# A change to a kernel

A Trainium2 kernel in raw Bass. Each change is traced through the code before it is run; then its result is given, and at the end why.

## The inputs

From the reference program:

~~~python
kernel_name = 'mk_seq_postln_d1_jaxref_r8_ddb7d6'
~~~

The reference program's inputs, by name, type and shape:

~~~text
L0_attn_x: float32 [2, 1024, 128]
L0_attn_norm_m_w: float32 [128]
L0_attn_in_proj_w: float32 [512, 128]
L0_attn_conv_w: float32 [256, 1, 4]
L0_attn_conv_b: float32 [256]
L0_attn_x_proj_w: float32 [33, 256]
L0_attn_dt_w: float32 [256, 1]
L0_attn_dt_b: float32 [256]
L0_attn_A_log: float32 [256, 16]
L0_attn_D_skip: float32 [256]
L0_attn_out_proj_w: float32 [128, 256]
L0_attn_norm_attn_w: float32 [128]
L0_attn_q_w: float32 [128, 128]
L0_attn_k_w: float32 [64, 128]
L0_attn_v_w: float32 [64, 128]
L0_attn_o_w: float32 [128, 128]
L0_attn_norm_ffn_w: float32 [128]
L0_attn_gate_w: float32 [341, 128]
L0_attn_up_w: float32 [341, 128]
L0_attn_down_w: float32 [128, 341]
L0_ffn_w1: float32 [128, 512]
L0_ffn_b1: float32 [512]
L0_ffn_w2: float32 [512, 128]
L0_ffn_b2: float32 [128]
~~~

## The kernel

This version passes the check below. Parts that the changes do not touch are left out, as marked.

~~~python
import concourse.bass as bass
from concourse import mybir
from contextlib import ExitStack
BATCH, SEQ, D = 2, 1024, 128
DI, NSTATE, DCONV = 256, 16, 4
HEADS, KV, HD = 4, 2, 32
FFN, MLP = 341, 512
CT = 512
NC = SEQ // CT
NH = DI // 128
NS, DS = 4, 32
NG, DG = NSTATE // NS, DI // DS
QT = SEQ // 128
FM = [128, 128, FFN - 256]
MM = MLP // 128
EPS_RMS, EPS_LN = 1e-6, 1e-5
W_COLS = {"in": 512, "xp": 2 * 33, "nm": 1, "na": 1, "nf": 1, "cb": 2, "dtw": 2, "dtb": 2, "dsk": 2,
          "b1": 4, "alog": 32, "out": 256, "q": 128, "k": 64, "v": 64, "o": 128, "gate": FFN,
          "up": FFN, "down": 384, "w1": 512, "w2": 512}
C_COLS = {"ident": 128, "center": 128, "mean": 128, "selD": 4 * 128, "sum": 32, "mask": 128, "ones": 128,
# ... lines 21 to 30 left out
SIGNALS = {
    "a_ready": 1, "nega_ready": 1, "square_ready": 8, "meansq_ready": 8, "log_ready": 8, "rstd_ready": 8, "xn_ready": 2,
# ... lines 33 to 45 left out
    "rden_ready": 2, "attn_stored": 2,
    "oproj_ready": 2, "h2_ready": 2, "xn3_ready": 2,
    "gateup_ready": 6, "gtanh_ready": 6, "gsilu_ready": 6, "swiglu_ready": 6,
    "down_ready": 2, "h3_ready": 2, "sum_ready": 2, "centered_ready": 2, "ln1_ready": 2, "ln1bias_ready": 2,
# ... lines 50 to 52 left out
def build(nc, x, wts, cst, convw, b2, out):
# ... lines 54 to 57 left out
    with ctx:
# ... lines 59 to 64 left out
        def W(name, a=0, b=None):
            at, n = W_AT[name]
            return w_sb[:, at + a:at + (n if b is None else b)]
        def C(name):
            at, n = C_AT[name]
            return c_sb[:, at:at + n]
# ... lines 71 to 79 left out
        wgate_sb = sb("wgate_sb", [128, FFN])
        wup_sb = sb("wup_sb", [128, FFN])
        wdown_sb = sb("wdown_sb", [128, 3, D])
# ... lines 83 to 89 left out
        x_sb = sb("x_sb", [128, SEQ])
        rstd_sb = sb("rstd_sb", [128, NC, CT])
        xn_sb = sb("xn_sb", [128, DCONV - 1 + SEQ])
        xs_sb = sb("xs_sb", [128, NC, NH, CT])
        zs_sb = sb("zs_sb", [128, NC, NH, CT])
        bc_sb = sb("bc_sb", [128, NC, CT], bf16)
        selbc_sb = sb("selbc_sb", [128, 32, 32], bf16)
        dt_sb = sb("dt_sb", [128, NC, NH, CT])
        e_sb = sb("e_sb", [128, NC, NH, CT])
        l_sb = sb("l_sb", [128, NC, NH, CT])
        delta_sb = sb("delta_sb", [128, NC, NH, CT])
        du_sb = sb("du_sb", [128, NC, NH, CT])
        brep_sb = sb("brep_sb", [128, NC, NG, CT])
        crep_sb = sb("crep_sb", [128, NC, NG, CT])
# ... lines 104 to 110 left out
        v_sb, th_sb = drive_sb, state_sb[:, 0:4, :]
# ... lines 112 to 116 left out
        h1_sb = zs_sb[:, 0, :, :].rearrange("p a t -> p (a t)")
        xn2_sb = e_sb[:, 0, :, :].rearrange("p a t -> p (a t)")
        attn_sb = l_sb[:, 1, :, :].rearrange("p a t -> p (a t)")
# ... lines 120 to 122 left out
        rest_sb = drive_sb[:, :, :].rearrange("p (c w) t -> p c w t", c=NC)
# ... lines 124 to 132 left out
        negmax_sb = sb("negmax_sb", [128, QT * HEADS])
        maxpart_sb = sb("maxpart_sb", [128, NC, 16, 2], bf16)
        rden_sb = rstd_sb
        h2_sb = du_sb[:, 0, :, :].rearrange("p a t -> p (a t)")
        swi_sb = brep_sb[:, :, 0:3, :]
        s_sb = delta_sb[:, 0, :, :]
        ln1_sb = delta_sb[:, 1, :, :]
        gelu_sb = crep_sb
        stats_sb = sb("stats_sb", [128, QT, 6])
        mv_sb = sb("mv_sb", [128, QT, 2])
        lv_sb = sb("lv_sb", [128, QT])
        spare_sb = sb("spare_sb", [128, 1])
        rs2_sb = sb("rs2_sb", [128, QT])
        ps = ctx.enter_context(nc.psum_tensor("ps", [128, 8 * CT], fp32))
        def bank(k, a=0, b=CT, rows=slice(0, 128)):
            return ps[rows, k * CT + a:k * CT + b]
        DU_BANK = [2, 6]
        XPROJ_BANK = [4, 6]
        B_BANK, C_BANK = [2, 0, 6, 6], [4, 4, 6, 6]
# ... lines 152 to 159 stand in the diff
        x_loaded = sem("x_loaded")
        out_free = sem("out_free")
        setup_dve = sem("setup_dve")
        setup_pool = sem("setup_pool")
        S = {name: sem(name) for name in SIGNALS}
        def twice(tile):
            return tile.rearrange("p (w t) -> p w t", w=1).to_broadcast([128, 2, CT])
        def turns(b):
            return lambda name, k: b * SIGNALS[name] + k
        def stack_target(u):
            c, m, pair = stack_unit(u)
            at = slice(c * CT, (c + 1) * CT)
            return kstack[0:96, m, :, at] if pair == 0 else qstack[0:96, m, 2 * pair - 2:2 * pair, at]
        block = ctx.enter_context(nc.Block())
        N_SETUP_DVE = 3
        @block.sync
        def _(sp):
            sp.dma_start(x_sb[:, :], x[:, 0:SEQ]).then_inc(x_loaded, 16)
            sp.dma_start(c_sb[:, :], cst).then_inc(consts_loaded, 16)
# ... lines 179 to 183 left out
            for b in range(BATCH):
                n = (b + 1) % BATCH
                sp.wait_ge(S["sum_ready"], NC * (b + 1))
                sp.dma_start(x_sb[:, :], x[:, n * SEQ:(n + 1) * SEQ]).then_inc(x_loaded, 16)
# ... lines 188 to 191 left out
        def _(pool):
# ... lines 193 to 196 left out
            nc.gpsimd.tensor_scalar(wbc_sb[:, :, :, :],
                                    W("xp").rearrange("p (h n) -> p h n", h=NH)[:, :, 0:32]
                                    .rearrange("p h (a n) -> p h a n", a=1).to_broadcast([128, NH, 3, 32]),
                                    0.5, 1.0, ALU.mult, ALU.mult)
            for h in range(NH):
                nc.gpsimd.tensor_scalar(wdt_sb[:, h, :], W("xp", 33 * h + 32, 33 * h + 33).to_broadcast([128, 128]),
                                        0.5, 1.0, ALU.mult, ALU.mult)
            nc.gpsimd.tensor_scalar(dskh_sb[:, :], W("dsk"), 0.5, 1.0, ALU.mult, ALU.mult)
            pool.wait_ge(consts_loaded, 16)
            for n, scale in ((0, 0.5), (1, 1.0)):
                last = nc.gpsimd.tensor_scalar(selbc_sb[:, 16 * n:16 * n + 16, :],
                                               C("sum")[:, 16 * n:16 * n + 16].rearrange("p (n a) -> p n a", a=1)
                                               .to_broadcast([128, 16, 32]), scale, 1.0, ALU.mult, ALU.mult)
            last.then_inc(setup_pool, 1)
            pool.wait_ge(rest_loaded, 16)
            pool.wait_ge(consts_loaded, 16)
            nc.gpsimd.tensor_scalar(wout_sb[:, :, :].rearrange("p h n -> p (h n)"), W("out"), 0.5, 1.0, ALU.mult,
                                    ALU.mult)
            nc.gpsimd.tensor_scalar(wq_sb[:, :], W("q"), W("na"), float(HD) ** -0.5, ALU.mult, ALU.mult)
            nc.gpsimd.tensor_scalar(wk_sb[:, :, :].rearrange("p (k r) d -> p k r d", k=KV),
                                    W("k").rearrange("p (k a d) -> p k a d", k=KV, a=1)
                                    .to_broadcast([128, KV, HEADS // KV, HD]), W("na"), 1.0, ALU.mult, ALU.mult)
            nc.gpsimd.tensor_scalar(wv_sb[:, :], W("v"), W("na"), 1.0, ALU.mult, ALU.mult)
            nc.gpsimd.tensor_scalar(wgate_sb[:, :], W("gate"), W("nf"), 1.0, ALU.mult, ALU.mult)
            nc.gpsimd.tensor_scalar(wup_sb[:, :], W("up"), W("nf"), 1.0, ALU.mult, ALU.mult)
            nc.gpsimd.tensor_scalar(wdown_sb[:, :, :].rearrange("p h n -> p (h n)"), W("down"), 0.5, 1.0, ALU.mult,
                                    ALU.mult)
            nc.gpsimd.tensor_copy(identb[:, :], C("ident"))
            nc.gpsimd.tensor_copy(maskb[:, :], C("mask")).then_inc(setup_pool, 1)
            with pool.Fori(0, BATCH) as b:
                count = turns(b)
                pool.wait_ge(S["delta_ready"], count("delta_ready", 2))
                nc.gpsimd.tensor_tensor(du_sb[:, 1, :, :], delta_sb[:, 1, :, :], xs_sb[:, 1, :, :],
                                        ALU.mult).then_inc(S["du1_ready"], 1)
                for k in range(32):
# ... lines 232 to 240 left out
                    nc.gpsimd.tensor_tensor(hc_sb[:, slot:slot + 2, :], state_sb[:, st:st + 2, :],
                                            twice(crep_sb[:, c, ng, :]), ALU.mult).then_inc(S["hc_ready"], 1)
                for c in range(NC):
                    at = slice(c * CT, (c + 1) * CT)
# ... lines 245 to 247 left out
                for c in range(NC):
                    pool.wait_ge(S["ln1_ready"], count("ln1_ready", c + 1))
                    nc.gpsimd.tensor_tensor(s_sb[:, c, :], ln1_sb[:, c, :], b2_sb[:, :].to_broadcast([128, CT]),
                                            ALU.add).then_inc(S["ln1bias_ready"], 1)
        @block.scalar
        def _(act):
            act.wait_ge(setup_pool, 1)
            def squares(src, k):
                nc.scalar.activation(sq_sb[:, k % 2, :], src, ACT.Square).then_inc(S["square_ready"], 1)
            def rstd(count, k, eps):
                act.wait_ge(S["meansq_ready"], count("meansq_ready", k + 1))
                nc.scalar.activation(log_sb[:, k % 2, :], bank(MEANSQ[k]), ACT.Ln,
                                     bias=eps_sb[:, eps:eps + 1]).then_inc(S["log_ready"], 1)
                act.wait_ge(S["log_ready"], count("log_ready", k + 1))
                nc.scalar.activation(rstd_sb[:, k % 2, :], log_sb[:, k % 2, :], ACT.Exp,
                                     scale=-0.5).then_inc(S["rstd_ready"], 1)
            def first_squares(x_loads, k):
                act.wait_ge(x_loaded, x_loads)
                for c in range(NC):
                    squares(x_sb[:, c * CT:(c + 1) * CT], k + c)
            act.preload_act_table_set(LN_EXP)
            first_squares(16, 0)
            for c in range(NC):
                rstd(turns(0), c, 0)
            with act.Fori(0, BATCH) as b:
                count = turns(b)
                act.wait_ge(loaded, 32)
                nc.scalar.activation(a_sb[:, :], W("alog"), ACT.Exp).then_inc(S["a_ready"], 1)
                act.preload_act_table_set("exp_and_others")
                act.wait_ge(setup_dve, N_SETUP_DVE)
                def tanh_x(u):
                    act.wait_ge(S["inproj_ready"], count("inproj_ready", u + 1))
                    half = u % 2
                    nc.scalar.activation(v_sb[:, u, :], bank(IN_BANK[u]), ACT.Identity, bias=W("cb", half, half + 1))
                    nc.scalar.activation(th_sb[:, u, :], bank(IN_BANK[u]), ACT.Tanh, scale=0.5,
                                         bias=cbh_sb[:, half:half + 1]).then_inc(S["tanh_ready"], 1)
                def tanh_z(u):
                    act.wait_ge(S["inproj_ready"], count("inproj_ready", u + 1))
                    nc.scalar.activation(zs_sb[:, u // 2 - 2, u % 2, :], bank(IN_BANK[u]), ACT.Tanh,
                                         scale=0.5).then_inc(S["tanh_ready"], 1)
                def bc_part1(c):
                    act.wait_ge(S["bcraw_ready"], count("bcraw_ready", c + 1))
                    nc.scalar.activation(bc1_sb[0:96, c, :], bank(XPROJ_BANK[c], rows=slice(0, 96)),
# ... lines 291 to 302 left out
                def log1p(c):
                    act.wait_ge(S["expabs_ready"], count("expabs_ready", c + 1))
                    nc.scalar.activation(l_sb[:, c, :, :], e_sb[:, c, :, :], ACT.Ln,
                                         bias=C("ones")[:, 0:1]).then_inc(S["log1p_ready"], 1)
# ... lines 307 to 362 left out
                def store_stack(u):
                    act.wait_ge(S["stack_ready"], count("stack_ready", u + 1))
                    nc.scalar.activation(stack_target(u), banks(4 + 2 * (u % 2), 2, rows=slice(0, 96)),
                                         ACT.Copy).then_inc(S["stack_a_stored"], 1)
                act.wait_ge(S["h1_ready"], count("h1_ready", 1))
                squares(h1_sb[:, 0:CT], 2)
                rstd(count, 2, 0)
# ... lines 370 to 372 left out
                squares(h1_sb[:, CT:], 3)
                store_stack(0)
                rstd(count, 3, 0)
# ... lines 376 to 381 left out
                def max_rows(c):
                    act.wait_ge(S["scores_ready"], count("scores_ready", 19 + 15 * c))
                    nc.scalar.activation(qstack[96:98, 0, 0:2, c * CT:(c + 1) * CT],
                                         banks(ROW_BANK[c], 2, rows=slice(96, 98)), ACT.Copy).then_inc(S["maxrow_a_stored"], 1)
                def exponential(v):
                    c, j, h, q0 = st_unit(v)
                    act.wait_ge(S["scorest_ready"], count("scorest_ready", v + 1))
                    if v >= 8:
                        act.wait_ge(S["pv_ready"], count("pv_ready", v // 4 - 1))
                    if v >= 24:
                        act.wait_ge(S["probsum_ready"], count("probsum_ready", v // 4 - 5))
                    nc.scalar.activation(pt_sb[:, v // 4 % 2, h, q0:CT], bank(st_bank(v), q0, CT),
                                         ACT.Exp).then_inc(S["probs_ready"], 1)
                def inverse_sum(c):
                    if c == 0:
                        act.wait_ge(S["pv_ready"], count("pv_ready", 4))
                    else:
                        act.wait_ge(S["den_ready"], count("den_ready", 1))
                    nc.scalar.activation(log_sb[:, c, :], bank(7), ACT.Ln).then_inc(S["logden_ready"], 1)
                    act.wait_ge(S["logden_ready"], count("logden_ready", c + 1))
                    nc.scalar.activation(rden_sb[:, c, :], log_sb[:, c, :], ACT.Exp,
                                         scale=-1.0).then_inc(S["rden_ready"], 1)
                max_rows(0)
                for v in range(16):
# ... lines 406 to 430 stand in the diff
                    m = u % MM
# ... lines 432 to 438 stand in the diff
                    rstd(count, 8 + c, 0)
                act.wait_ge(S["meanvar_ready"], count("meanvar_ready", 8))
                nc.scalar.activation(lv_sb[:, :], mv_sb[:, :, 1], ACT.Ln,
                                     bias=eps_sb[:, 1:2]).then_inc(S["logvar_ready"], 1)
                act.wait_ge(S["logvar_ready"], count("logvar_ready", 1))
                nc.scalar.activation(rs2_sb[:, :], lv_sb[:, :], ACT.Exp,
                                     scale=-0.5).then_inc(S["rstd2_ready"], 1)
        @block.vector
        def _(dve):
            nc.vector.memset(kstack[96:98, 0, :, :], 1.0)
            dve.wait_ge(loaded, 32)
            nc.vector.tensor_scalar(win_sb[:, :], W("in"), W("nm"), None, ALU.mult).then_inc(setup_dve, 1)
            nc.vector.tensor_scalar(cbh_sb[:, :], W("cb"), 0.5, None, ALU.mult).then_inc(setup_dve, 1)
            dve.wait_ge(setup_dve, 2)
            for j in range(DCONV):
                last = nc.vector.tensor_tensor(wconv_sb[:, j, :], win_sb[:, 0:DI], convw_sb[:, j, :], ALU.mult)
            last.then_inc(setup_dve, 1)
            assert N_SETUP_DVE == 3
            def first_norm(count, x_loads, k):
                dve.wait_ge(x_loaded, x_loads)
                for c in range(NC):
                    dve.wait_ge(S["rstd_ready"], count("rstd_ready", k + c + 1))
                    nc.vector.tensor_tensor(xn_sb[:, DCONV - 1 + c * CT:DCONV - 1 + (c + 1) * CT],
                                            x_sb[:, c * CT:(c + 1) * CT], rstd_sb[:, c, :],
                                            ALU.mult).then_inc(S["xn_ready"], 1)
            first_norm(turns(0), 16, 0)
            with dve.Fori(0, BATCH) as b:
                count = turns(b)
                dve.wait_ge(setup_pool, 2)
                def gate_x(u):
                    dve.wait_ge(S["tanh_ready"], count("tanh_ready", u + 1))
                    nc.vector.scalar_tensor_tensor(out=xs_sb[:, u // 2, u % 2, :], in0=th_sb[:, u, :], scalar=1.0,
                                                   in1=v_sb[:, u, :], op0=ALU.add,
                                                   op1=ALU.mult).then_inc(S["gated_ready"], 1)
                def gate_z(u):
                    dve.wait_ge(S["tanh_ready"], count("tanh_ready", u + 1))
                    zs = zs_sb[:, u // 2 - 2, u % 2, :]
                    nc.vector.scalar_tensor_tensor(out=zs, in0=zs, scalar=1.0, in1=bank(IN_BANK[u]), op0=ALU.add,
                                                   op1=ALU.mult).then_inc(S["gated_ready"], 1)
                def dt(c):
                    dve.wait_ge(S["dtraw_ready"], count("dtraw_ready", c + 1))
                    for h in range(NH):
                        nc.vector.tensor_scalar(dt_sb[:, c, h, :], bank(XPROJ_BANK[c] + 1), W("dtw", h, h + 1),
                                                W("dtb", h, h + 1), ALU.mult, ALU.add).then_inc(S["dtpre_ready"], 1)
                def bc_rest(c):
                    dve.wait_ge(S["bc1_ready"], count("bc1_ready", c + 1))
                    nc.vector.scalar_tensor_tensor(out=bcrest_sb[0:96, c, :], in0=bc1_sb[0:96, c, :],
                                                   scalar=C("less1")[0:96, :],
                                                   in1=bank(XPROJ_BANK[c], rows=slice(0, 96)), op0=ALU.mult,
                                                   op1=ALU.add).then_inc(S["bcrest_ready"], 1)
                def bc_parts(c):
                    dve.wait_ge(S["bc2_ready"], count("bc2_ready", c + 1))
                    nc.vector.scalar_tensor_tensor(out=bc_sb[0:96, c, :], in0=bc2_sb[0:96, c, :],
                                                   scalar=C("less2")[0:96, :], in1=bcrest_sb[0:96, c, :],
                                                   op0=ALU.mult, op1=ALU.add).then_inc(S["bcparts_ready"], 1)
# ... lines 494 to 497 left out
                def round_u(c):
                    dve.wait_ge(S["expabs_ready"], count("expabs_ready", c + 1))
                    nc.vector.tensor_scalar(u_sb[:, c, :, :], e_sb[:, c, :, :], 1.0, None,
                                            ALU.add).then_inc(S["u_ready"], 1)
                def residue(c):
                    dve.wait_ge(S["u_ready"], count("u_ready", c + 1))
                    nc.vector.scalar_tensor_tensor(out=u_sb[:, c, :, :], in0=u_sb[:, c, :, :], scalar=-1.0,
                                                   in1=e_sb[:, c, :, :], op0=ALU.add,
                                                   op1=ALU.subtract).then_inc(S["resid_ready"], 1)
                def relu_log(c):
                    dve.wait_ge(S["log1p_ready"], count("log1p_ready", c + 1))
                    nc.vector.scalar_tensor_tensor(out=delta_sb[:, c, :, :], in0=dt_sb[:, c, :, :], scalar=0.0,
                                                   in1=l_sb[:, c, :, :], op0=ALU.max,
                                                   op1=ALU.add).then_inc(S["relulog_ready"], 1)
# ... lines 512 to 516 left out
                nc.vector.tensor_scalar(nega_sb[:, :], a_sb[:, :], -1.0, None, ALU.mult).then_inc(S["nega_ready"], 1)
# ... lines 518 to 530 left out
                nc.vector.tensor_tensor(du_sb[:, 0, :, :], delta_sb[:, 0, :, :], xs_sb[:, 0, :, :],
                                        ALU.mult).then_inc(S["du0_ready"], 1)
# ... lines 533 to 538 left out
                def drive(k):
# ... lines 540 to 547 left out
                    nc.vector.tensor_tensor(drive_sb[:, slot:slot + 2, :], banks(DU_BANK[k // 4 % 2], 2),
                                            twice(brep_sb[:, c, ng, :]), ALU.mult).then_inc(S["drive_ready"], 1)
                def finish_y(k):
                    h, c = k // NC, k % NC
                    dve.wait_ge(S["hc_summed"], count("hc_summed", 32 * h + 8 * c + 24))
                    nc.vector.scalar_tensor_tensor(out=y_sb[:, c, h, :], in0=xs_sb[:, c, h, :],
                                                   scalar=dskh_sb[:, h:h + 1], in1=bank(4 + c), op0=ALU.mult,
                                                   op1=ALU.add).then_inc(S["yskip_ready"], 1)
                    dve.wait_ge(S["yskip_ready"], count("yskip_ready", k + 1))
                    nc.vector.tensor_tensor(y_sb[:, c, h, :], y_sb[:, c, h, :], zs_sb[:, c, h, :],
                                            ALU.mult).then_inc(S["y_ready"], 1)
                def add_mamba(c):
                    dve.wait_ge(S["outproj_ready"], count("outproj_ready", c + 1))
                    nc.vector.tensor_tensor(h1_sb[:, c * CT:(c + 1) * CT], x_sb[:, c * CT:(c + 1) * CT], bank(2 + c),
                                            ALU.add).then_inc(S["h1_ready"], 1)
                drive(0)
                for i in range(64):
# ... lines 565 to 576 left out
                    nc.vector.tensor_tensor_scan(state_sb[:, i % NST, :], decay_sb[:, i % NDEC, :],
                                                 drive_sb[:, i % NDRV, :], first,
                                                 ALU.mult, ALU.add).then_inc(S["state_ready"], 1)
# ... lines 580 to 589 left out
                def attention_norm(c):
                    dve.wait_ge(S["rstd_ready"], count("rstd_ready", 2 + c + 1))
                    nc.vector.tensor_tensor(xn2_sb[:, c * CT:(c + 1) * CT], h1_sb[:, c * CT:(c + 1) * CT],
                                            rstd_sb[:, c, :], ALU.mult).then_inc(S["xn2_ready"], 1)
# ... lines 594 to 598 left out
                def store_stack(u):
                    dve.wait_ge(S["stack_ready"], count("stack_ready", u + 1))
                    nc.vector.tensor_copy(stack_target(u), banks(4 + 2 * (u % 2), 2, rows=slice(0, 96))
# ... lines 602 to 615 left out
                def max_rows(c):
                    dve.wait_ge(S["scores_ready"], count("scores_ready", 19 + 15 * c))
                    nc.vector.tensor_copy(qstack[96:98, 0, 2:4, c * CT:(c + 1) * CT],
                                          banks(ROW_BANK[c] + 2, 2, rows=slice(96, 98))
                                          ).then_inc(S["maxrow_b_stored"], 1)
                def weighted_values(c):
                    dve.wait_ge(S["rden_ready"], count("rden_ready", c + 1))
                    nc.vector.tensor_tensor(attn_sb[:, c * CT:(c + 1) * CT], rden_sb[:, c, :], bank(6),
                                            ALU.mult).then_inc(S["attn_stored"], 1)
                for n in range(QT * HEADS):
                    K = (n // HEADS + 1) * 128
                    dve.wait_ge(S["scores_ready"], count("scores_ready", n + n // 18 + 1))
                    nc.vector.tensor_reduce(negmax_sb[:, n:n + 1], ps[:, scores_bank(n) * CT:scores_bank(n) * CT + K], AX.X,
                                            ALU.max, negate=True).then_inc(S["max_ready"], 1)
                    if n in (4, 7):
                        store_stack(n)
                    if n == 3:
                        rest(1)
                    if n == 14:
                        dve.wait_ge(S["v_ready"], count("v_ready", 1))
                        nc.vector.tensor_copy(vt_sb[:, :, :].rearrange("p a n -> p (a n)"),
                                              bank(4)).then_inc(S["v_stored"], 1)
                    if n % 16 == 15:
                        max_parts(n // 16)
# ... lines 640 to 645 stand in the diff
                    probs = pt_sb[:, g % 2, :, q0:CT]
                    dve.wait_ge(S["probs_ready"], count("probs_ready", 4 * g + 4))
                    if g == 4:
                        nc.vector.tensor_copy(probsum_sb[:, :, :], probs).then_inc(S["probsum_ready"], 1)
                    else:
# ... lines 651 to 685 stand in the diff
                    nc.vector.bn_stats(stats_sb[:, t, :], bank(6 + t // 4, (t % 4) * 128, (t % 4) * 128 + 128)
                                       ).then_inc(S["stats_ready"], 1)
                dve.wait_ge(S["stats_ready"], count("stats_ready", QT))
                nc.vector.memset(spare_sb[:, :], 0.0)
                for t in range(QT):
                    nc.vector.bn_aggr(mv_sb[:, t, :], stats_sb[:, t, :]).then_inc(S["meanvar_ready"], 1)
                first_norm(count, 16 * b + 32, 8)
                dve.wait_ge(S["rstd2_ready"], count("rstd2_ready", 1))
                dve.wait_ge(S["meanvar_ready"], count("meanvar_ready", 8))
                dve.wait_ge(out_free, 16 * b + 16)
                for t in range(QT):
                    last = nc.vector.tensor_scalar(out_sb[:, t, :],
                                                   bank(6 + t // 4, (t % 4) * 128, (t % 4) * 128 + 128),
                                                   mv_sb[:, t, 0:1], rs2_sb[:, t:t + 1], ALU.subtract, ALU.mult)
                last.then_inc(S["out_ready"], 1)
        @block.tensor
        def _(pe):
            mm = nc.tensor.matmul
            def meansq(count, k):
                pe.wait_ge(S["square_ready"], count("square_ready", k + 1))
                mm(bank(MEANSQ[k]), C("mean"), sq_sb[:, k % 2, :], start=True,
                   stop=True).then_inc(S["meansq_ready"], 1)
            pe.wait_ge(consts_loaded, 16)
            for c in range(NC):
                meansq(turns(0), c)
            with pe.Fori(0, BATCH) as b:
                count = turns(b)
                pe.wait_ge(setup_dve, N_SETUP_DVE)
                def in_proj(u):
                    c, half = u // 2 % 2, u % 2
                    pe.wait_ge(S["xn_ready"], count("xn_ready", c + 1))
                    if u == 4:
                        pe.wait_ge(S["tanh_ready"], count("tanh_ready", 3))
                    if u == 5:
                        pe.wait_ge(S["crep0_stored"], count("crep0_stored", 2))
                    if u > 5:
                        pe.wait_ge(S["gated_ready"], count("gated_ready", u))
                    if u < 4:
                        for j in range(DCONV):
                            last = mm(bank(IN_BANK[u]), wconv_sb[:, j, half * 128:(half + 1) * 128],
                                      xn_sb[:, c * CT + j:c * CT + j + CT], start=(j == 0), stop=(j == DCONV - 1))
                    else:
                        last = mm(bank(IN_BANK[u]), win_sb[:, DI + half * 128:DI + (half + 1) * 128],
                                  xn_sb[:, DCONV - 1 + c * CT:DCONV - 1 + (c + 1) * CT], start=True, stop=True)
                    last.then_inc(S["inproj_ready"], 1)
                def x_proj_dt(c):
                    pe.wait_ge(S["gated_ready"], count("gated_ready", 2 * c + 2))
                    for h in range(NH):
                        last = mm(bank(XPROJ_BANK[c] + 1), wdt_sb[:, h, :], xs_sb[:, c, h, :], start=(h == 0),
                                  stop=(h == NH - 1))
                    last.then_inc(S["dtraw_ready"], 1)
                def x_proj_bc(c):
                    for h in range(NH):
                        last = mm(bank(XPROJ_BANK[c], rows=slice(0, 96)),
                                  wbc_sb[:, h, :, :].rearrange("p a n -> p (a n)"), xs_sb[:, c, h, :],
                                  start=(h == 0), stop=(h == NH - 1))
                    last.then_inc(S["bcraw_ready"], 1)
                def spread_b(k):
# ... lines 744 to 750 left out
                    for w in range(2):
                        n = 4 * (2 * (k % 2) + w)
                        last = mm(bank(B_BANK[k] + w), selbc_sb[0:96, n:n + 4, :].rearrange("p n r -> p (n r)"),
                                  bc_sb[0:96, c, :], start=True, stop=True)
                    last.then_inc(S["brep_ready"], 1)
                def spread_c(k):
# ... lines 757 to 763 left out
                    for w in range(2):
                        n = 16 + 4 * (2 * (k % 2) + w)
                        last = mm(bank(C_BANK[k] + w), selbc_sb[0:96, n:n + 4, :].rearrange("p n r -> p (n r)"),
                                  bc_sb[0:96, c, :], start=True, stop=True)
                    last.then_inc(S["crep_ready"], 1)
# ... lines 769 to 780 left out
                def spread(q, k, src, ready):
                    pr, c, _, _ = scan_tile(8 * q)
                    for s in range(2):
                        h, j = (2 * pr + s) // 4, (2 * pr + s) % 4
                        last = mm(bank(k + s), C("selD")[:, 128 * j:128 * j + 128], src[:, c, h, :], start=True,
                                  stop=True)
                    last.then_inc(S[ready], 1)
                def out_proj(c):
# ... lines 789 to 791 left out
                    pe.wait_ge(S["y_ready"], count("y_ready", NC + c + 1))
                    for h in range(NH):
                        last = mm(bank(2 + c), wout_sb[:, h, :], y_sb[:, c, h, :], start=(h == 0), stop=(h == NH - 1))
                    last.then_inc(S["outproj_ready"], 1)
                def qk(c):
# ... lines 797 to 799 left out
                    xn2 = xn2_sb[:, c * CT:(c + 1) * CT]
                    mm(bank(2 * c), wq_sb[:, :], xn2, start=True, stop=True)
                    mm(bank(2 * c + 1), wk_sb[:, :, :].rearrange("p a n -> p (a n)"), xn2, start=True,
                       stop=True).then_inc(S["qk_ready"], 1)
                def values():
                    pe.wait_ge(S["stack_a_stored"], count("stack_a_stored", 8))
                    for t in range(QT):
                        last = mm(bank(4, 64 * t, 64 * t + 64), xn2_sb[:, t * 128:(t + 1) * 128], wv_sb[:, :],
                                  start=True, stop=True)
                    last.then_inc(S["v_ready"], 1)
# ... lines 810 to 824 left out
                for i in range(64):
# ... lines 826 to 838 left out
                    if i == 60:
                        meansq(count, 2)
# ... lines 841 to 851 left out
                    mm(bank(4 + c, rows=slice(32 * j, 32 * j + 32)), C("sum"), hc_sb[:, i % NHC, :],
# ... lines 853 to 855 left out
                def scores(n):
# ... lines 857 to 861 left out
                    if n == 6:
                        pe.wait_ge(S["rest1_ready"], count("rest1_ready", NC))
# ... lines 864 to 872 left out
                    for k0 in range(0, K, CT):
                        k1 = min(k0 + CT, K)
                        mm(bank(scores_bank(n) + k0 // CT, 0, k1 - k0), qstack[0:96, 0, h, i * 128:(i + 1) * 128],
                           kstack[0:96, 0, h // 2, k0:k1], start=True, stop=(k1 < K))
                    mm(bank(scores_bank(n) + k0 // CT, k1 - k0 - 128, k1 - k0), identb[:, :], maskb[:, :],
                       start=False, stop=True).then_inc(S["scores_ready"], 1)
                def max_rows(c):
# ... lines 880 to 883 left out
                    for h in range(HEADS):
                        for i in range(4):
                            last = mm(bank(ROW_BANK[c] + h, i * 128, (i + 1) * 128, rows=slice(96, 98)),
                                      maxpart_sb[:, c, i * HEADS + h, :], identb[:, :], start=True, stop=True)
                    last.then_inc(S["scores_ready"], 1)
                def scores_t(v):
# ... lines 890 to 903 left out
                    at = slice(c * CT + q0, (c + 1) * CT)
                    mm(o, kstack[0:98, 0, h // 2, j * 128:(j + 1) * 128], qstack[0:98, 0, h, at], start=True,
                       stop=False)
                    last = mm(o, kstack[0:96, 1, h // 2, j * 128:(j + 1) * 128], qstack[0:96, 1, h, at], start=False,
                              stop=(j < 4 * c))
                    if j >= 4 * c:
                        last = mm(bank(st_bank(v), q0, q0 + 128), maskb[:, :], identb[:, :], start=False, stop=True)
                    last.then_inc(S["scorest_ready"], 1)
                def weighted(g):
                    c, j, _, q0 = st_unit(4 * g)
                    pe.wait_ge(S["probs_ready"], count("probs_ready", 4 * g + 4))
                    if g == 4:
                        pe.wait_ge(S["attn_stored"], count("attn_stored", 1))
                    for k in (6, 7) if c == 0 else (6,):
                        for h in range(HEADS):
                            kv = h // (HEADS // KV)
                            last = mm(bank(k, q0, CT, rows=slice(32 * h, 32 * h + 32)),
                                      vt_sb[:, j, kv * HD:(kv + 1) * HD] if k == 6 else C("ones")[:, 0:32],
                                      pt_sb[:, g % 2, h, q0:CT], start=(j == 0), stop=(j == 4 * c + 3))
                    last.then_inc(S["pv_ready"], 1)
                def stack(u):
                    c, m, pair = stack_unit(u)
                    which, parts = (1, K_PARTS) if pair == 0 else (0, Q_PARTS)
                    pe.wait_ge(S["part3_ready" if m else "part2_ready"], count("part3_ready" if m else "part2_ready", c + 1))
                    if u >= 2:
                        pe.wait_ge(S[stack_reader(u - 2)], count(stack_reader(u - 2), stack_reads(u - 2)))
                    for e in range(2):
                        row = 64 * e if pair == 0 else 64 * (pair - 1) + 32 * e
                        rows = slice(row, row + 32)
                        for g, n in enumerate(parts[m]):
# ... lines 934 to 939 stand in the diff
                qk(1)
                for n in range(18):
                    scores(n)
                    if 3 <= n < 12:
                        stack(n)
                    if n == 12:
                        values()
                max_rows(0)
                for v in range(16):
                    scores_t(v)
                    if v + 18 < 32:
                        scores(v + 18)
                    if v % 4 == 3 and v > 3:
                        weighted(v // 4 - 1)
                max_rows(1)
                weighted(3)
                for g in range(4, 12):
                    for v in range(4 * g, 4 * g + 4):
# ... lines 958 to 1004 stand in the diff
                for c in range(NC):
                    pe.wait_ge(S["gelu_ready"], count("gelu_ready", MM * (c + 1)))
                    pe.wait_ge(S["ln1bias_ready"], count("ln1bias_ready", c + 1))
                    for t in range(4):
                        o = bank(6 + c, t * 128, (t + 1) * 128)
                        for m in range(MM):
                            mm(o, gelu_sb[:, c, m, t * 128:(t + 1) * 128], W("w2", m * 128, (m + 1) * 128),
                               start=(m == 0), stop=False)
                        last = mm(o, s_sb[:, c, t * 128:(t + 1) * 128], C("ident"), start=False, stop=True)
                    last.then_inc(S["mlpout_ready"], 1)
def scan_tile(i):
    return i // 16, (i // 8) % 2, (i // 2) % 4, i % 2
def stack_unit(u):
    return u // 6, u // 3 % 2, u % 3
def stack_reader(u):
    return "stack_b_stored" if u in (1, 4, 7) else "stack_a_stored"
def stack_reads(u):
    return sum(stack_reader(v) == stack_reader(u) for v in range(u + 1))
# ... lines 1023 to 1031 left out
def kernel(**inputs):
# ... lines 1033 to 1038 left out
    down = np.zeros((384, D), np.float32)
    down[:FFN] = f["attn_down_w"].T
    alog = f["attn_A_log"].reshape(DG, DS, NG, NS).transpose(3, 1, 0, 2).reshape(128, DG * NG)
    parts = {
        "in": f["attn_in_proj_w"].T, "xp": halves(f["attn_x_proj_w"].T, 2), "out": halves(f["attn_out_proj_w"].T, 2),
        "q": f["attn_q_w"].T, "k": f["attn_k_w"].T, "v": f["attn_v_w"].T, "o": f["attn_o_w"].T,
        "gate": f["attn_gate_w"].T, "up": f["attn_up_w"].T, "down": halves(down, 3),
        "w1": f["ffn_w1"], "w2": halves(f["ffn_w2"], 4),
# ... lines 1047 to 1054 left out
    consts = {
        "ident": eye, "center": eye - np.float32(1 / 128), "mean": np.full((128, 128), 1 / 128, np.float32),
# ... lines 1057 to 1073 left out
~~~

## The check

Each version is built for the chip and then run in the instruction-level simulator with its race detector on. The run must end, and the outputs must be finite and agree with the reference within bounds. A version can fail by a data race, a semaphore race, a deadlock, NaN or inf, wrong values, a read of memory that it has not written, or a refusal by the build. The simulator fills memory that was never written with NaN and refuses most reads of bytes that still belong to an earlier tile.

## Change 1, to the kernel above

~~~diff
--- before.py
+++ after.py
@@ -152,8 +152,9 @@
         IN_BANK = [0, 1, 2, 3, 2, 5, 5, 5]
         def banks(k, n, rows=slice(0, 128)):
             return ps[rows, k * CT:(k + n) * CT].rearrange("p (w t) -> p w t", w=n)
+        OPROJ_BANK = [7, 6]
         ROW_BANK = [4, 0]
-        MEANSQ = [4, 5, 4, 2, 6, 7, 6, 7, 4, 5]
+        MEANSQ = [4, 5, 4, 2, 7, 7, 6, 7, 0, 1]
         loaded = sem("loaded")
         rest_loaded = sem("rest_loaded")
         consts_loaded = sem("consts_loaded")
@@ -406,25 +407,30 @@
                     exponential(v)
                 max_rows(1)
                 inverse_sum(0)
+                def swiglu_squares(c):
+                    act.wait_ge(S["h2_ready"], count("h2_ready", c + 1))
+                    squares(h2_sb[:, c * CT:(c + 1) * CT], 4 + c)
                 for v in range(16, 48):
                     exponential(v)
+                    if v == 27:
+                        swiglu_squares(0)
+                    if v == 35:
+                        rstd(count, 4, 0)
                 inverse_sum(1)
-                for c in range(NC):
-                    act.wait_ge(S["h2_ready"], count("h2_ready", c + 1))
-                    squares(h2_sb[:, c * CT:(c + 1) * CT], 4 + c)
-                    rstd(count, 4 + c, 0)
+                swiglu_squares(1)
+                rstd(count, 5, 0)
                 act.preload_act_table_set("exp_and_others")
                 for u in range(6):
                     rows = slice(0, FM[u % 3])
                     act.wait_ge(S["gateup_ready"], count("gateup_ready", u + 1))
                     if u >= 4:
                         act.wait_ge(S["gsilu_ready"], count("gsilu_ready", u - 3))
-                    nc.scalar.activation(th_sb[rows, u % 4, :], bank(2 * (u % 2), rows=rows), ACT.Tanh,
+                    nc.scalar.activation(th_sb[rows, u % 4, :], bank(2 * (u % 3), rows=rows), ACT.Tanh,
                                          scale=0.5).then_inc(S["gtanh_ready"], 1)
                 act.preload_act_table_set(LN_EXP)
                 for c in range(NC):
                     act.wait_ge(S["centered_ready"], count("centered_ready", c + 1))
-                    squares(bank(4 + c), 6 + c)
+                    squares(bank(c), 6 + c)
                 for c in range(NC):
                     rstd(count, 6 + c, 1)
                 for u in range(8):
@@ -432,7 +438,7 @@
                     if u == 4:
                         first_squares(16 * b + 32, 8)
                     act.wait_ge(S["mlp_ready"], count("mlp_ready", u + 1))
-                    nc.scalar.activation(gelu_sb[:, u // MM, m, :], bank(u % 4), ACT.Gelu,
+                    nc.scalar.activation(gelu_sb[:, u // MM, m, :], bank(2 + u % 4), ACT.Gelu,
                                          bias=W("b1", m, m + 1)).then_inc(S["gelu_ready"], 1)
                 act.preload_act_table_set(LN_EXP)
                 for c in range(NC):
@@ -640,6 +646,31 @@
                     if n == 16:
                         max_rows(0)
                 max_rows(1)
+                def add_attention(c):
+                    dve.wait_ge(S["oproj_ready"], count("oproj_ready", c + 1))
+                    nc.vector.tensor_tensor(h2_sb[:, c * CT:(c + 1) * CT], h1_sb[:, c * CT:(c + 1) * CT],
+                                            bank(OPROJ_BANK[c]), ALU.add).then_inc(S["h2_ready"], 1)
+                def swiglu_norm(c):
+                    dve.wait_ge(S["rstd_ready"], count("rstd_ready", 4 + c + 1))
+                    nc.vector.tensor_tensor(xn2_sb[:, c * CT:(c + 1) * CT], h2_sb[:, c * CT:(c + 1) * CT],
+                                            rstd_sb[:, c, :], ALU.mult).then_inc(S["xn3_ready"], 1)
+                def swiglu(u):
+                    c, m = u // 3, u % 3
+                    rows = slice(0, FM[m])
+                    dve.wait_ge(S["gtanh_ready"], count("gtanh_ready", u + 1))
+                    nc.vector.scalar_tensor_tensor(out=v_sb[rows, u % 4, :], in0=th_sb[rows, u % 4, :], scalar=1.0,
+                                                   in1=bank(2 * (u % 3), rows=rows), op0=ALU.add,
+                                                   op1=ALU.mult).then_inc(S["gsilu_ready"], 1)
+                    dve.wait_ge(S["gsilu_ready"], count("gsilu_ready", u + 1))
+                    nc.vector.tensor_tensor(swi_sb[rows, c, m, :], v_sb[rows, u % 4, :],
+                                            bank(2 * (u % 3) + 1, rows=rows), ALU.mult).then_inc(S["swiglu_ready"], 1)
+                def add_residuals(c):
+                    dve.wait_ge(S["down_ready"], count("down_ready", c + 1))
+                    nc.vector.tensor_tensor(s_sb[:, c, :], h2_sb[:, c * CT:(c + 1) * CT], bank(6 + c),
+                                            ALU.add).then_inc(S["h3_ready"], 1)
+                    dve.wait_ge(S["h3_ready"], count("h3_ready", c + 1))
+                    nc.vector.tensor_tensor(s_sb[:, c, :], s_sb[:, c, :], x_sb[:, c * CT:(c + 1) * CT],
+                                            ALU.add).then_inc(S["sum_ready"], 1)
                 weighted_values(0)
                 for g in range(4, 12):
                     _, _, _, q0 = st_unit(4 * g)
@@ -651,35 +682,21 @@
                         dve.wait_ge(S["probsum_ready"], count("probsum_ready", g - 4))
                         nc.vector.tensor_tensor(probsum_sb[:, :, q0:CT], probsum_sb[:, :, q0:CT], probs,
                                                 ALU.add).then_inc(S["probsum_ready"], 1)
+                    if g == 5:
+                        add_attention(0)
+                    if g == 9:
+                        swiglu_norm(0)
                 weighted_values(1)
-                for c in range(NC):
-                    dve.wait_ge(S["oproj_ready"], count("oproj_ready", c + 1))
-                    nc.vector.tensor_tensor(h2_sb[:, c * CT:(c + 1) * CT], h1_sb[:, c * CT:(c + 1) * CT], bank(c),
-                                            ALU.add).then_inc(S["h2_ready"], 1)
-                for c in range(NC):
-                    dve.wait_ge(S["rstd_ready"], count("rstd_ready", 4 + c + 1))
-                    nc.vector.tensor_tensor(xn2_sb[:, c * CT:(c + 1) * CT], h2_sb[:, c * CT:(c + 1) * CT],
-                                            rstd_sb[:, c, :], ALU.mult).then_inc(S["xn3_ready"], 1)
+                add_attention(1)
+                swiglu_norm(1)
                 for u in range(6):
-                    c, m = u // 3, u % 3
-                    rows = slice(0, FM[m])
-                    dve.wait_ge(S["gtanh_ready"], count("gtanh_ready", u + 1))
-                    nc.vector.scalar_tensor_tensor(out=v_sb[rows, u % 4, :], in0=th_sb[rows, u % 4, :], scalar=1.0,
-                                                   in1=bank(2 * (u % 2), rows=rows), op0=ALU.add,
-                                                   op1=ALU.mult).then_inc(S["gsilu_ready"], 1)
-                    dve.wait_ge(S["gsilu_ready"], count("gsilu_ready", u + 1))
-                    nc.vector.tensor_tensor(swi_sb[rows, c, m, :], v_sb[rows, u % 4, :],
-                                            bank(2 * (u % 2) + 1, rows=rows), ALU.mult).then_inc(S["swiglu_ready"], 1)
-                for c in range(NC):
-                    dve.wait_ge(S["down_ready"], count("down_ready", c + 1))
-                    nc.vector.tensor_tensor(s_sb[:, c, :], h2_sb[:, c * CT:(c + 1) * CT], bank(6 + c),
-                                            ALU.add).then_inc(S["h3_ready"], 1)
-                    dve.wait_ge(S["h3_ready"], count("h3_ready", c + 1))
-                    nc.vector.tensor_tensor(s_sb[:, c, :], s_sb[:, c, :], x_sb[:, c * CT:(c + 1) * CT],
-                                            ALU.add).then_inc(S["sum_ready"], 1)
+                    if u == 5:
+                        add_residuals(0)
+                    swiglu(u)
+                add_residuals(1)
                 for c in range(NC):
                     dve.wait_ge(S["rstd_ready"], count("rstd_ready", 6 + c + 1))
-                    nc.vector.tensor_tensor(ln1_sb[:, c, :], rstd_sb[:, c, :], bank(4 + c),
+                    nc.vector.tensor_tensor(ln1_sb[:, c, :], rstd_sb[:, c, :], bank(c),
                                             ALU.mult).then_inc(S["ln1_ready"], 1)
                 for t in range(QT):
                     dve.wait_ge(S["mlpout_ready"], count("mlpout_ready", t // 4 + 1))
@@ -934,6 +951,30 @@
                             last = mm(bank(4 + 2 * (u % 2) + e, rows=slice(32 * g, 32 * g + 32)), identb[:, rows],
                                       part_sb[n][:, which, c * CT:(c + 1) * CT], start=True, stop=True)
                     last.then_inc(S["stack_ready"], 1)
+                def o_proj(c):
+                    pe.wait_ge(S["attn_stored"], count("attn_stored", c + 1))
+                    mm(bank(OPROJ_BANK[c]), W("o"), attn_sb[:, c * CT:(c + 1) * CT], start=True,
+                       stop=True).then_inc(S["oproj_ready"], 1)
+                def gate_up(u):
+                    c, m = u // 3, u % 3
+                    rows = slice(0, FM[m])
+                    pe.wait_ge(S["xn3_ready"], count("xn3_ready", c + 1))
+                    if u >= 3:
+                        pe.wait_ge(S["swiglu_ready"], count("swiglu_ready", u - 2))
+                    xn3 = xn2_sb[:, c * CT:(c + 1) * CT]
+                    mm(bank(2 * (u % 3), rows=rows), wgate_sb[:, m * 128:m * 128 + FM[m]], xn3, start=True, stop=True)
+                    mm(bank(2 * (u % 3) + 1, rows=rows), wup_sb[:, m * 128:m * 128 + FM[m]], xn3, start=True,
+                       stop=True).then_inc(S["gateup_ready"], 1)
+                def down(c):
+                    for m in range(3):
+                        pe.wait_ge(S["swiglu_ready"], count("swiglu_ready", 3 * c + m + 1))
+                        last = mm(bank(6 + c), wdown_sb[0:FM[m], m, :], swi_sb[0:FM[m], c, m, :], start=(m == 0),
+                                  stop=(m == 2))
+                    last.then_inc(S["down_ready"], 1)
+                def center(c):
+                    pe.wait_ge(S["sum_ready"], count("sum_ready", c + 1))
+                    mm(bank(c), C("center"), s_sb[:, c, :], start=True,
+                       stop=True).then_inc(S["centered_ready"], 1)
                 for u in range(3):
                     stack(u)
                 meansq(count, 3)
@@ -958,47 +999,36 @@
                         scores_t(v)
                     if g > 4:
                         weighted(g - 1)
+                    if g == 5:
+                        o_proj(0)
+                    if g == 7:
+                        meansq(count, 4)
                 weighted(11)
                 pe.wait_ge(S["probsum_ready"], count("probsum_ready", 8))
+                pe.wait_ge(S["xn3_ready"], count("xn3_ready", 1))
                 for h in range(HEADS):
                     last = mm(bank(7, rows=slice(32 * h, 32 * h + 32)), C("ones")[:, 0:32], probsum_sb[:, h, :],
                               start=True, stop=True)
                 last.then_inc(S["den_ready"], 1)
-                for c in range(NC):
-                    pe.wait_ge(S["attn_stored"], count("attn_stored", c + 1))
-                    mm(bank(c), W("o"), attn_sb[:, c * CT:(c + 1) * CT], start=True,
-                       stop=True).then_inc(S["oproj_ready"], 1)
-                for c in range(NC):
-                    meansq(count, 4 + c)
-                for u in range(6):
-                    c, m = u // 3, u % 3
-                    rows = slice(0, FM[m])
-                    pe.wait_ge(S["xn3_ready"], count("xn3_ready", c + 1))
-                    pe.wait_ge(S["h2_ready"], count("h2_ready", 2))
-                    if u >= 2:
-                        pe.wait_ge(S["swiglu_ready"], count("swiglu_ready", u - 1))
-                    xn3 = xn2_sb[:, c * CT:(c + 1) * CT]
-                    mm(bank(2 * (u % 2), rows=rows), wgate_sb[:, m * 128:m * 128 + FM[m]], xn3, start=True, stop=True)
-                    mm(bank(2 * (u % 2) + 1, rows=rows), wup_sb[:, m * 128:m * 128 + FM[m]], xn3, start=True,
-                       stop=True).then_inc(S["gateup_ready"], 1)
-                for c in range(NC):
-                    for m in range(3):
-                        pe.wait_ge(S["swiglu_ready"], count("swiglu_ready", 3 * c + m + 1))
-                        last = mm(bank(6 + c), wdown_sb[0:FM[m], m, :], swi_sb[0:FM[m], c, m, :], start=(m == 0),
-                                  stop=(m == 2))
-                    last.then_inc(S["down_ready"], 1)
-                for c in range(NC):
-                    pe.wait_ge(S["sum_ready"], count("sum_ready", c + 1))
-                    mm(bank(4 + c), C("center"), s_sb[:, c, :], start=True,
-                       stop=True).then_inc(S["centered_ready"], 1)
-                for c in range(NC):
-                    meansq(count, 6 + c)
+                gate_up(0)
+                o_proj(1)
+                gate_up(1)
+                meansq(count, 5)
+                for u in range(2, 5):
+                    gate_up(u)
+                down(0)
+                gate_up(5)
+                center(0)
+                down(1)
+                meansq(count, 6)
+                center(1)
+                meansq(count, 7)
                 for u in range(8):
                     c, m = u // MM, u % MM
                     pe.wait_ge(S["ln1_ready"], count("ln1_ready", c + 1))
                     if u >= 4:
                         pe.wait_ge(S["gelu_ready"], count("gelu_ready", u - 3))
-                    mm(bank(u % 4), W("w1", m * 128, (m + 1) * 128), ln1_sb[:, c, :], start=True,
+                    mm(bank(2 + u % 4), W("w1", m * 128, (m + 1) * 128), ln1_sb[:, c, :], start=True,
                        stop=True).then_inc(S["mlp_ready"], 1)
                 for c in range(NC):
                     meansq(count, 8 + c)
~~~

### Trace

1. Hunks in order.
 - `OPROJ_BANK = [7, 6]` is new. `MEANSQ` becomes `[4,5,4,2,7,7,6,7,0,1]`: entry 4 goes 6→7, entries 8 and 9 go 4,5→0,1.
 - ACT: `swiglu_squares(0)` follows v=27 and `rstd(4)` follows v=35; chunk 1 stays after `inverse_sum(1)`. Tanh reads bank `2*(u%3)`, centered squares read bank c, Gelu reads bank `2+u%4`.
 - DVE: the tail becomes functions. `add_attention(0)` follows g=5, `swiglu_norm(0)` follows g=9, `add_residuals(0)` precedes `swiglu(5)`, and ln1 reads bank c.
 - PE: new `o_proj`, `gate_up`, `down`, `center`. `o_proj(0)` is at g=5, `meansq(4)` at g=7, an xn3_ready wait precedes the sums in bank 7, the tail is reordered, and mlp writes bank `2+u%4`.

2. Bank 7 early. `weighted(0..3)` writes it and `inverse_sum(0)` reads it with Ln. `o_proj(0)` waits attn_stored 1, which follows rden_ready 1 and thus logden_ready 1. `add_attention(0)` reads bank 7 and raises h2_ready 1; ACT squares after that, and `meansq(4)` waits square_ready 5. The Ln of `rstd(4)` leads to rstd_ready 5, `swiglu_norm(0)` and xn3_ready 1, which PE awaits before the den matmuls. `st_bank` is left out, so its use of bank 7 cannot be read.

3. Could the early steps deadlock? ACT after v=27 needs h2_ready 1. PE at g=5 issues scores_t 20..23, `weighted(4)` (probs_ready 20) and `o_proj(0)`; DVE at g=5 needs probs_ready 24. All of these precede v=27. At g=7 PE needs probs_ready 28 for `weighted(6)`, then square_ready 5, available after v=27. Exponential 32 needs pv_ready 7 and probsum_ready 3, and both arrive. `rstd(4)` after v=35 finds `meansq(4)` issued. DVE at g=9 needs probs_ready 40; v=36..39 need probsum_ready 4, given by g=7. No cycle is visible.

4. Shared SBUF. `rden_sb` is `rstd_sb`. `rstd(4)` overwrites slot 0 after the attn_stored 1, oproj, h2, square, meansq chain, so `weighted_values(0)` has read it. Slot 1 takes rden for chunk 1, then `rstd(5)` after the same chain for chunk 1. `sq_sb` slot 0 is rewritten by squares 6 after `rstd(4)` waited meansq_ready. `xn2_sb` half 0 is rewritten at g=9; `values()` finished before DVE's v_ready wait at n=14. `h2_sb` is `du_sb[:,0]`; printed lines show no attention-phase reader, while other aliases stand in left-out lines.

5. Tail banks. `weighted(11)` waits probs_ready 48, so every exponential has released its bank before `gate_up(0)` writes banks 0 and 1. `gate_up(1)` takes 2,3, `gate_up(2)` takes 4,5, and `gate_up(3)` returns to 0,1 with swiglu_ready 1. `gate_up(5)` waits swiglu_ready 3. These match the modulo of three. `o_proj(1)` on bank 6 waits attn_stored 2.

6. The removed h2_ready 2 wait protected bank reuse. `meansq(5)` waits square_ready 6, whose ACT instruction waited h2_ready 2, so `down(0)` on bank 6 follows `add_attention(1)`. `down(1)` on bank 7 follows xn3_ready 2 at `gate_up(3)`, hence the Ln of `rstd(5)`.

7. Tail progress: PE runs gate_up 2..4, `down(0)` (swiglu_ready 3), `gate_up(5)`, `center(0)`. DVE runs swiglu 0..4, then `add_residuals(0)`, which needs only down_ready 1. `center(0)` gets sum_ready 1; `down(1)` gets swiglu_ready 6. `meansq(6)` needs square_ready 7, and ACT needs only centered_ready 1 for it. `center(1)` and `meansq(7)` then follow sum_ready 2. No deadlock.

8. `center(0)` writes bank 0, last read by swiglu(3)'s first operation and its Tanh. DVE waited gtanh_ready 4 and gsilu_ready 4 before raising sum_ready 1. `center(1)` writes bank 1 after `down(1)` waited swiglu_ready 6. Mlp banks 2..5 are free through that same wait, and u≥4 waits gelu_ready u−3.

9. `MEANSQ[8]`, `MEANSQ[9]` = 0, 1. `meansq(8)` and `meansq(9)` come after PE waited ln1_ready 2 at u=4, so the ln1 reads are complete. ACT's centered squares were complete before those too. The writes are safe.

10. Who reuses banks 0 and 1 afterwards? `in_proj(u)` of batch 1 with `IN_BANK = [0,1,2,3,...]`. For u below 4 its only wait is for `count("xn_ready", c + 1)`, with `c, half = u // 2 % 2, u % 2`. For u=0, c=0: xn_ready 3. `first_norm` raised it after rstd_ready for k=8, whose Ln read bank 0, so bank 0 is ordered.

11. For u=1, c is again 0, so `in_proj(1)` writes bank 1 with the same xn_ready 3. The last reader of bank 1 is the `rstd(9)` Ln: `log_sb[:,1] <- bank(MEANSQ[9])`. DVE raises xn_ready 3 after rstd_ready 9 of that turn, which is the Exp of `rstd(8)`. ACT issues the Ln of `rstd(9)` only after that Exp. Nothing in the xn_ready 3 chain includes it.

12. Does another wait close it? PE's last waits in batch 0 are gelu_ready 8 and ln1bias_ready 2. ACT issues all Gelus before `rstd(8)`, so these say nothing about `rstd(9)`. The next turn begins with `setup_dve`, long satisfied. xn_ready 4 would cover it, but `in_proj` waits for that only at u=2. The `Fori` loops are per engine with counts carried by `turns(b)`; no barrier is printed. The direct calls of `in_proj` are left out, though inproj_ready `u + 1` implies increasing u.

13. Earlier, `MEANSQ[9]` was 5, and bank 5's next writer, `x_proj_dt(0)`, waits gated_ready 2. That follows ACT's Tanh for u=1, issued after `rstd(9)`, whose log_ready ACT itself awaited. The move to bank 1 loses this. On time the Ln (about 0.6 µs) probably finishes during the DVE multiply, so values would likely stay right, but the order rests on luck. The Trainium skill's PSUM page says a TensorE write and a ScalarE read on one bank and quadrant at once collide, and asks for a semaphore guard by bank.

14. Weighing: the attention overlap and tail reorder are closed by the xn3_ready, square_ready and swiglu_ready waits. The unclosed pair is ACT's Ln of bank 1 in `rstd(9)` of batch 0 against PE's `in_proj(1)` of batch 1. The forecast is a data race on PSUM bank 1, with a hidden wait before `in_proj` the main way it could pass.

Verdict before the run: it fails with a data race (chance of passing: 17 in 100).

### Result

The version failed with a data race.

~~~text
PsumBankConflict: PSUM bank conflict (core 0): PE WRITE(ps) and the earlier Activation READ(ps) both use PSUM bank 1, partitions 0-31, and nothing orders them: the earlier instruction is Activation instruction #203 and engine PE is only synchronized with Activation instructions through #202.
Prior Instruction I-1080 : ACT Activation wait:S[meansq_ready]>=R[Activation_tmp_1077] out=[dt.float32@log_sb_set+512:[[1024, 128], [1, 512]]] in=[dt.float32@ps_set+512:[[4096, 128], [1, 512]], dt.float32@eps_sb_set:[[2, 128], [1, 1]], 1, 0] func=ActivationFunctionType.Ln  update:S[log_ready]++1
Current Instruction I-2057 :  PE Matmult wait:S[xn_ready]>=R[PE_tmp_2049] out=[dt.float32@ps_set+512:[[4096, 128], [1, 512]]] in=[dt.float32@xn_sb_set:[[1027, 128], [1, 512]], dt.float32@wconv_sb_set+128:[[1024, 128], [1, 128]]] start_tensor_calc=True stop_tensor_calc=False tile_size=(128, 128) tile_position=(0, 0) 
~~~

## Trying a fix

Step 11 found this fault. Activation #203 is the `Ln` of `rstd(9)`, which reads bank 1 and raises `log_ready`; the PE matmul is `in_proj(1)`, whose `xn_ready` wait reaches only #202, the `Exp` of `rstd(8)`. `MEANSQ[9]` moving from 5 to 1 exposed it. PE needs that `Ln`'s own signal.

~~~diff
--- before.py
+++ after.py
@@ -732,4 +732,6 @@
                     c, half = u // 2 % 2, u % 2
                     pe.wait_ge(S["xn_ready"], count("xn_ready", c + 1))
+                    if u == 1:
+                        pe.wait_ge(S["log_ready"], count("log_ready", 2))
                     if u == 4:
                         pe.wait_ge(S["tanh_ready"], count("tanh_ready", 3))
~~~

With `log_ready` at 8 a turn, count 2 in batch 1 is 10, raised by the `Ln` of `rstd(9)` in batch 0; in batch 0 it is 2, raised before the loop. That `Ln` needs only `meansq(9)`, already issued, so no cycle arises, and later increments follow in ACT order. The main risk is a second conflict in batch 1, where left-out lines use other banks, but their printed waits look unchanged. Chance of passing: 90 in 100.

The patched version passed the check.

The run confirms the `log_ready` wait in the simulator; the patched version was not run on a chip. It cures the fault: PE waits for the bank's last reader itself, 10 in batch 1. It gives up a start of `in_proj(1)` before that read ends, and in batch 0 it also holds `in_proj(1)` for the `Ln` of `rstd(1)`, which read bank 5 and needs no such order; `in_proj(0)` and the change's reordering are untouched. The try's "PE needs that `Ln`'s own signal" is too strict: as step 12 says, `xn_ready` 4 would cover the read as well, though it would also make PE wait for the second multiply. That left-out lines use other banks was a guess. No other printed place needs mending.

## Why change 1 failed

The rule is that two engines on one PSUM bank and quadrant need an order between them. It stands in the message and on the Trainium skill's PSUM page, which says that an overlap raises an error on the chip and mostly corrupts the read. Whether the accesses overlap in time there was not run. Before the change, `x_proj_dt(0)` was the next printed writer of the bank, and its gated_ready 2 followed ACT's own wait on the `log_ready` of `rstd(9)`.

The trace in hindsight. The forecast was right, for the right cause. Steps 10 to 12 decided it, step 11 naming exactly the reported pair. Step 13's "probably finishes during the DVE multiply" is not settled. The Trainium skill's ScalarE and VectorE pages give, with the pointer bias `eps_sb`, (512+335)/1.2 ≈ 706 ns by one formula and (172+512)/1.2 = 570 ns by the errata cycle table, and an fp32 `tensor_tensor` of 512 takes 691 ns, which lies between the two. The result settles step 12's doubt about a hidden wait before `in_proj`: none orders the pair. The patched version's pass also shows, in the simulator, no failure from step 2's unseen `st_bank` or step 4's unseen aliases.

To carry over. When a PSUM bank table moves a use at the end of a loop turn, find the first writer of the new bank in the next turn, and check that its own wait, or an earlier one on its engine, covers the last reader of that same bank, not merely the reader of the neighbouring chunk.
